# A change to a kernel

A Trainium2 kernel in raw Bass. Each change is traced through the code before it is run; then its result is given, and at the end why.

## The inputs

The reference program's inputs, by name, type and shape:

~~~text
x: float32 [10000, 512]
src: int32 [5000]
dst: int32 [5000]
edge_attr_64: float32 [5000, 64]
L0_gnn_W_e: float32 [64, 512]
L0_gnn_b_e: float32 [512]
L0_gnn_W1: float32 [512, 1024]
L0_gnn_b1: float32 [1024]
L0_gnn_g1: float32 [1024]
L0_gnn_beta1: float32 [1024]
L0_gnn_W2: float32 [1024, 512]
L0_gnn_b2: float32 [512]
L0_gnn_g2: float32 [512]
L0_gnn_beta2: float32 [512]
L0_gnn_eps: float32 []
L0_ffn_controller: float32 [512, 16, 4]
L0_ffn_f1: float32 [512, 16, 4, 32]
L0_ffn_f2: float32 [16, 4, 32, 512]
~~~

## The kernel

This version passes the check below. Parts that the changes do not touch are left out, as marked.

~~~python
import numpy as np
import concourse.bass as bass
from concourse import mybir
from contextlib import ExitStack
F32 = mybir.dt.float32
F32R = mybir.dt.float32r
I32 = mybir.dt.int32
ALU = mybir.AluOpType
ACT = mybir.ActivationFunctionType
AX = mybir.AxisListType
N, H = 10000, 512
E, ED = 5000, 64
P = 128
KH = H // P
# ... lines 15 to 26 stand in the diff
RT = CW // SUB
GT = 16
NE, NS, FF = 16, 4, 32
ES = NE * NS
GB = P // GT
TB = 8
BW = TB * P
NB = -(-N // BW)
F2P = 4
QB = ES // GT
UB = 3
def wait_apart(eng, met, *waits):
    found = [(sem, value if isinstance(value, int) else eng.to_reg(value)) for sem, value in waits]
# ... lines 40 to 335 stand in the diff
    dve.wait_ge(hi_done, k + 1)
    nc_v.tensor_tensor(lo[:, k, :], whole[:, k, :], hi[:, k, :].bitcast(F32), ALU.subtract).then_inc(lo_done, 1)
def product(nc, out, w_hi, w_lo, a_hi, a_lo, chunks, m, ready=None):
    cols = slice(m * P, (m + 1) * P)
    for k in range(chunks):
        if ready:
            ready(k)
        nc.tensor.matmul(out, w_hi[:, k, cols], a_hi[:, k, :], start=(k == 0), stop=False)
        nc.tensor.matmul(out, w_hi[:, k, cols], a_lo[:, k, :], start=False, stop=False)
        last = nc.tensor.matmul(out, w_lo[:, k, cols], a_hi[:, k, :], start=False, stop=(k == chunks - 1))
    return last
def gnn_up(nc, sem, psum, ident, mhalf, x, agg, w1, vec, h1T, stats1, W2, w2):
    with ExitStack() as ctx:
        def sb(name, shape, dt=F32):
            return ctx.enter_context(nc.sbuf_tensor(name, shape, dt))
        whi, wlo = w1["hi"], w1["lo"]
        b1c, epsc, ope = vec["b1"], vec["eps"], sb("one_plus_eps", [P, 1])
        xt = [sb(f"xt{i}", [P, SUB, H]) for i in range(2)]
        at = [sb(f"at{i}", [P, SUB, H]) for i in range(2)]
        ht = sb("ht", [P, SUB, H])
        st = sb("st", [P, SUB, 6])
        mv = sb("mv", [P, SUB, 2])
        ve, rs, rse = sb("ve", [P, SUB]), sb("rs", [P, SUB]), sb("rse", [P, SUB])
        hhi = [sb(f"hhi{i}", [P, KH, CW], F32R) for i in range(2)]
        hlo = [sb(f"hlo{i}", [P, KH, CW], F32R) for i in range(2)]
        h1o = [sb(f"h1o{i}", [P, KF, CW]) for i in range(2)]
        tb, mb = psum[0:KH], psum[4:8]
        w2ld, w2h, w2l = sem("w2_loaded"), sem("w2_hi_done"), sem("w2_lo_done")
# ... lines 364 to 367 left out
        bst, bag, vpe, rst, rsd = sem("xstats"), sem("xmeanvar"), sem("xvar_eps"), sem("xrstd"), sem("xrstd_eps")
        opr = sem("ope_ready")
        nrm, hrd = sem("x_normalized"), sem("h_ready")
        tpr, hir, lor = sem("h_transposed"), sem("h_hi_ready"), sem("h_lo_ready")
        mmr, evr, str_ = sem("h1_psum"), sem("h1_evicted"), sem("h1_stats")
        def span(c):
            return bass.ds(c * CW, CW)
        def chunks(eng, body):
            body(1, 1)
            body(2, 0)
            with eng.Fori(1, (NCH - 2) // 2) as it:
# ... lines 379 to 381 left out
        def static(c, least):
            return isinstance(c, int) and c < least
        with nc.Block() as block:
            @block.sync
            def _(sp):
                def load(c, b):
                    if not static(c, 2):
                        sp.wait_ge(hrd, (c - 1) * SUB)
                    for table, to, done in ((x, xt, ldx), (agg, at, lda)):
                        rows = table[span(c), :].rearrange("(j p) h -> p j h", p=RT)
                        for p0, p1 in ((0, RT // 16 * 16), (RT // 16 * 16, RT)):
                            sp.dma_start(to[b][p0:p1, :, :], rows[p0:p1]).then_inc(done[b], 16)
                def store(c, b):
                    sp.wait_ge(evr, (c + 1) * KF)
                    sp.dma_start(h1T[:, :, span(c)].rearrange("m p n -> p m n"), h1o[b][:, :, :]).then_inc(sto[b], 16)
                load(0, 0)
                load(1, 1)
                sp.dma_start(w2["whole"][:, :, :], W2.rearrange("(k p) n -> p k n", p=P)).then_inc(w2ld, 16)
                load(2, 0)
                store(0, 0)
                with sp.Fori(0, (NCH - 4) // 2) as it:
                    load(it * 2 + 3, 1)
                    store(it * 2 + 1, 1)
                    load(it * 2 + 4, 0)
                    store(it * 2 + 2, 0)
                load(NCH - 1, 1)
                store(NCH - 3, 1)
                store(NCH - 2, 0)
                for m in range(0, KF, 2):
                    sp.wait_ge(evr, (NCH - 1) * KF + m + 2)
                    sp.dma_start(h1T[m:m + 2, :, span(NCH - 1)].rearrange("m p n -> p m n"), h1o[1][:, m:m + 2, :])\
# ... lines 413 to 417 left out
            def _(pool):
                def root(c, b):
                    pool.wait_ge(vpe, c + 1)
                    nc.gpsimd.tensor_tensor(rs[0:RT, :], ve[0:RT, :], mhalf[0:RT, 0:SUB], ALU.pow).then_inc(rst, 1)
                root(0, 0)
                def body(c, b):
                    root(c, b)
                    if isinstance(c, int) and c <= 2:
                        half = range((c - 1) * KF // 2, c * KF // 2)
                        pool.wait_ge(w2ld, 16)
                        for k in half:
                            nc.gpsimd.tensor_copy(w2["hi"][:, k, :], w2["whole"][:, k, :]).then_inc(w2h, 1)
                        for k in half:
                            pool.wait_ge(w2h, k + 1)
                            nc.gpsimd.tensor_tensor(w2["lo"][:, k, :], w2["whole"][:, k, :],
                                                    w2["hi"][:, k, :].bitcast(F32), ALU.subtract).then_inc(w2l, 1)
# ... lines 434 to 436 left out
            def _(dve):
                nc.vector.tensor_scalar_add(ope[:, :], epsc[:, :], 1.0).then_inc(opr, 1)
                dve.wait_ge(opr, 1)
                def prepare(c, b):
                    dve.wait_ge(ldx[b], (c - b) * 16 + 32)
                    for j in range(SUB):
                        nc.vector.bn_stats(st[0:RT, j, :], xt[b][0:RT, j, :]).then_inc(bst, 1)
                    for j in range(SUB):
                        wait_apart(dve, (opr, 1), (bst, c * SUB + j + 1))
                        nc.vector.bn_aggr(mv[0:RT, j, :], st[0:RT, j, :]).then_inc(bag, 1)
                    dve.wait_ge(bag, c * SUB + SUB)
                    nc.vector.tensor_scalar_add(ve[0:RT, :], mv[0:RT, :, 1], EPS).then_inc(vpe, 1)
                    dve.wait_ge(rst, c + 1)
                    nc.vector.tensor_scalar(rse[0:RT, :], rs[0:RT, :], ope[0:RT, 0:1], None, ALU.mult).then_inc(rsd, 1)
                    dve.wait_ge(rsd, c + 1)
                    if not static(c, 1):
                        dve.wait_ge(tpr, c * KH)
                    for j in range(SUB):
                        nc.vector.tensor_scalar(ht[0:RT, j, :], xt[b][0:RT, j, :], mv[0:RT, j, 0:1], rse[0:RT, j:j + 1],
                                                ALU.subtract, ALU.mult).then_inc(nrm, 1)
                    dve.wait_ge(lda[b], (c - b) * 16 + 32)
                    for j in range(SUB):
                        dve.wait_ge(nrm, c * SUB + j + 1)
                        nc.vector.tensor_tensor(ht[0:RT, j, :], ht[0:RT, j, :], at[b][0:RT, j, :], ALU.add).then_inc(hrd, 1)
                def low(c, b):
                    if not static(c, 2):
                        dve.wait_ge(mmr, (c - 1) * KF)
                    for k in range(KH):
                        dve.wait_ge(hir, c * KH + k + 1)
                        nc.vector.tensor_tensor(hlo[b][:, k, :], tb[k][:, 0:CW], hhi[b][:, k, :].bitcast(F32),
                                                ALU.subtract).then_inc(lor, 1)
                def stats(c, b, m0, m1):
                    for m in range(m0, m1):
                        dve.wait_ge(evr, c * KF + m + 1)
                        nc.vector.bn_stats(stats1[:, m, bass.ds(c * 6, 6)], h1o[b][:, m, :]).then_inc(str_, 1)
# ... lines 472 to 482 left out
            def _(act):
                def high(c, b):
                    if not static(c, 2):
                        act.wait_ge(mmr, (c - 1) * KF)
                    for k in range(KH):
                        act.wait_ge(tpr, c * KH + k + 1)
                        nc.scalar.activation(hhi[b][:, k, :], tb[k][:, 0:CW], ACT.Copy).then_inc(hir, 1)
                def evict(c, b, m0, m1):
# ... lines 491 to 496 left out
                    for m in range(m0, m1):
                        act.wait_ge(mmr, c * KF + m + 1)
                        nc.scalar.activation(h1o[b][:, m, :], mb[m % 4][:, 0:CW], ACT.Identity,
                                             bias=b1c[:, m:m + 1]).then_inc(evr, 1)
# ... lines 501 to 508 left out
            def _(pe):
                def turn(c, b):
                    if static(c, 1):
                        for j in range(SUB):
                            pe.wait_ge(hrd, j + 1)
                            for k in range(KH):
                                last = nc.tensor.transpose(tb[k][:, j * RT:(j + 1) * RT],
                                                           ht[0:RT, j, k * P:(k + 1) * P], ident[0:RT, 0:RT])
                                if j == SUB - 1:
                                    last.then_inc(tpr, 1)
                        return
                    pe.wait_ge(hrd, (c + 1) * SUB)
                    pe.wait_ge(lor, c * KH)
                    for k in range(KH):
                        for j in range(SUB):
                            last = nc.tensor.transpose(tb[k][:, j * RT:(j + 1) * RT], ht[0:RT, j, k * P:(k + 1) * P],
                                                       ident[0:RT, 0:RT])
                        last.then_inc(tpr, 1)
# ... lines 527 to 541 left out
    agr, vpe, rst, scr, tmr, shr = sems
# ... lines 543 to 552 left out
def gnn_down(nc, sem, psum, mhalf, h1T, vec, w2, h2T, stats1, stats2):
    with ExitStack() as ctx:
        def sb(name, shape, dt=F32):
            return ctx.enter_context(nc.sbuf_tensor(name, shape, dt))
        whi, wlo = w2["hi"], w2["lo"]
        b2c, gc, bc = vec["b2"], vec["g1"], vec["beta1"]
        mv, ve, rs = sb("mv1", [P, KF, 2]), sb("ve1", [P, KF]), sb("rs1", [P, KF])
        sc, sh = sb("scale1", [P, KF]), sb("shift1", [P, KF])
        h1 = [sb(f"h1in{i}", [P, KF, CW]) for i in range(2)]
        aw = sb("a_whole", [P, KF, CW])
# ... lines 563 to 588 left out
                def load(c, b):
                    if not static(c, 2):
                        sp.wait_ge(hir, (c - 1) * KF)
                    sp.dma_start(h1[b][:, :, :], h1T[:, :, span(c)].rearrange("m p n -> p m n")).then_inc(ldh[b], 16)
# ... lines 593 to 684 left out
def mixture(nc, sem, psum, ident, mhalf, x, h2T, x1d, vec, controller, f1, f2, out, stats2):
    with ExitStack() as ctx:
        def sb(name, shape, dt=F32):
            return ctx.enter_context(nc.sbuf_tensor(name, shape, dt))
# ... lines 689 to 701 left out
        st, mv = sb("st2", [P, 6]), sb("mvx", [P, 2])
        ve, rs = sb("vex", [P, 1]), sb("rsx", [P, 1])
        xn = sb("xn2", [P, H])
# ... lines 705 to 732 left out
        bst, bag, vpe, rst = sem("x1_stats"), sem("x1_meanvar"), sem("x1_var_eps"), sem("x1_rstd")
        xnr, xhr, xlr, t2, xTr = sem("xn2_ready"), sem("xn2_hi_r"), sem("xn2_lo_r"), sem("xn2_transposed"), sem("xn2T_ready")
# ... lines 735 to 758 left out
        def exists(k, j):
            return k is not None and not (isinstance(k, int) and k == NB - 1 and j >= TB)
# ... lines 761 to 814 left out
        with nc.Block() as block:
# ... lines 816 to 942 left out
                def normalize(k, j):
                    t = k * TB + j
                    dve.wait_ge(rst, t + 1)
                    if not static(t, 1):
                        dve.wait_ge(t2, t)
                        dve.wait_ge(xlr, t)
                    nc.vector.tensor_scalar(xn[:, :], x1[j % 2][:, :], mv[:, 0:1], rs[:, 0:1],
                                            ALU.subtract, ALU.mult).then_inc(xnr, 1)
# ... lines 951 to 1072 left out
            def _(pe):
                def turn_g(k, kb, j, rowed):
# ... lines 1075 to 1080 left out
                    for c in range(KH):
                        last = nc.tensor.transpose(bA[:, c * P:(c + 1) * P],
                                                   gT[:, c, (j % 2) * P:(j % 2 + 1) * P], ident[:, :])
                    last.then_inc(t1, 1)
                def turn_x(k, j):
# ... lines 1086 to 1089 left out
                    for c in range(KH):
                        last = nc.tensor.transpose(bB[:, c * P:(c + 1) * P], xn[:, c * P:(c + 1) * P], ident[:, :])
                    last.then_inc(t2, 1)
                def logits(k, j):
# ... lines 1094 to 1100 left out
                    for c in range(KH):
                        last = nc.tensor.matmul(bL, cts[:, c, :], xT[:, c, :], start=(c == 0), stop=(c == KH - 1))
                    last.then_inc(lgp, 1)
                def turn_p(k, j):
# ... lines 1105 to 1107 left out
                    nc.tensor.transpose(bP, pn[j % 2][:, :].bitcast(F32), ident[0:ES, 0:ES]).then_inc(ptp, 1)
# ... lines 1109 to 1124 left out
                def rows(k, kb, j, turned):
                    if k is not None:
                        pe.wait_ge(x1r, k * TB + turned)
                    if not static(kb * TB + j, 1):
                        pe.wait_ge(rr, kb * TB + j)
                    pe.wait_ge(pTr, kb * TB + j + 1)
                    for b in range(QB):
                        last = nc.tensor.matmul(bA[:, b * P:(b + 1) * P], rep[:, b * P:(b + 1) * P], pT[:, j, :],
                                                start=True, stop=True)
                    last.then_inc(rp, 1)
                def inter(kb, u):
# ... lines 1136 to 1143 left out
                    for i in range(NS):
                        e = 4 * b + i
                        last = nc.tensor.matmul(bI[u % UB][32 * i:32 * i + 32, :],
                                                ibd[:, e, j, :, :].rearrange("p s g -> p (s g)"), f2s[:, e, :],
                                                start=True, stop=True)
                    last.then_inc(ip, 1)
# ... lines 1150 to 1159 left out
                def inner(k, h):
# ... lines 1161 to 1164 left out
                    for e in range(8 * h, 8 * h + 8):
                        for c in range(KH):
                            for s in range(NS):
                                es = e * NS + s
                                last = nc.tensor.matmul(
# ... lines 1170 to 1172 left out
                    last.then_inc(inp, 1)
                def body(k, kb):
                    turned, rowed = (0 if static(k, 1) else 2), 0
                    for what, n in schedule(k, kb):
# ... lines 1177 to 1189 left out
                        if what == "rows":
                            rows(k, kb, n, turned)
# ... lines 1192 to 1202 left out
def gnn_mixture(nc, x, src, dst, edge_attr, W_e, b_e, W1, b1, g1, beta1, W2, b2, g2, beta2, eps,
                controller, f1, f2, out):
    agg = nc.dram_tensor("aggregate", [N + TRASH, H], F32, kind="Internal").ap()
    h1T = nc.dram_tensor("h1T", [KF, P, N], F32, kind="Internal").ap()
    h2T = nc.dram_tensor("h2T", [KH, P, N], F32, kind="Internal").ap()
    x1d = nc.dram_tensor("x1", [NB * BW, H], F32, kind="Internal").ap()
    with ExitStack() as ctx:
        psum = [ctx.enter_context(nc.psum_tensor(f"bank{i}", [P, 512], F32)) for i in range(8)]
        ident = ctx.enter_context(nc.sbuf_tensor("ident", [P, P], F32))
        mhalf = ctx.enter_context(nc.sbuf_tensor("mhalf", [P, KF], F32))
        stats2 = ctx.enter_context(nc.sbuf_tensor("stats2", [P, KH, NCH * 6], F32))
        def sem(name):
            return ctx.enter_context(nc.semaphore(name))
        vectors = {"b1": b1, "g1": g1, "beta1": beta1, "b2": b2, "g2": g2, "beta2": beta2, "eps": eps}
        vec = {name: ctx.enter_context(nc.sbuf_tensor(f"{name}_by_channel", [P, max(v.shape[0] // P, 1)], F32))
               for name, v in vectors.items()}
        identity = sem("identity_ready")
        with nc.Block() as block:
            @block.gpsimd
            def _(pool):
                nc.gpsimd.memset(ident[:, :], 0.0).then_inc(identity, 1)
                pool.wait_ge(identity, 1)
                nc.gpsimd.affine_select(out=ident[:, :], in_=ident[:, :], compare_op=ALU.not_equal, fill=1.0,
                                        base=0, pattern=[[-1, P]], channel_multiplier=1).then_inc(identity, 1)
                pool.wait_ge(identity, 2)
                nc.gpsimd.memset(mhalf[:, :], -0.5).then_inc(identity, 1)
                pool.wait_ge(identity, 3)
            @block.tensor
            def _(pe):
                pe.wait_ge(identity, 3)
        with nc.sbuf_tensor("stats1", [P, KF, NCH * 6], F32) as stats1, ExitStack() as second:
            def split_buffers(ctx, name, chunks, width):
                return {part: ctx.enter_context(nc.sbuf_tensor(f"{name}_{part}", [P, chunks, width], F32R))
                        for part in ("hi", "lo")}
            w2 = split_buffers(second, "w2", KF, H)
            with ExitStack() as first:
                w1 = split_buffers(first, "w1", KH, F)
# ... lines 1240 to 1246 stand in the diff
_INS = ["x", "src", "dst", "edge_attr_64", "L0_gnn_W_e", "L0_gnn_b_e", "L0_gnn_W1", "L0_gnn_b1", "L0_gnn_g1",
        "L0_gnn_beta1", "L0_gnn_W2", "L0_gnn_b2", "L0_gnn_g2", "L0_gnn_beta2", "L0_gnn_eps", "L0_ffn_controller",
        "L0_ffn_f1", "L0_ffn_f2"]
def kernel(**inputs):
    import concourse.bacc as _bacc
    from concourse.bass_utils import run_bass_kernel_spmd as _run
    nc = _bacc.Bacc("TRN2", target_bir_lowering=False, num_devices=1)
    arrays, args = {}, []
    for name in _INS:
        a = np.ascontiguousarray(inputs[name])
        if a.ndim == 0:
            a = a.reshape(1)
        arrays[f"in_{name}"] = a
        args.append(nc.dram_tensor(f"in_{name}", a.shape, mybir.dt.from_np(a.dtype), kind="ExternalInput").ap())
    args.append(nc.dram_tensor("out_0", (N, H), F32, kind="ExternalOutput").ap())
    gnn_mixture(nc, *args)
    r = _run(nc, [arrays], core_ids=[0])
    return r.results[0]["out_0"]
~~~

## The check

Each version is built for the chip and then run in the instruction-level simulator with its race detector on. The run must end, and the outputs must be finite and agree with the reference within bounds. A version can fail by a data race, a semaphore race, a deadlock, NaN or inf, wrong values, a read of memory that it has not written, or a refusal by the build. The simulator fills memory that was never written with NaN and refuses most reads of bytes that still belong to an earlier tile.

## Change 1, to the kernel above

~~~diff
--- before.py
+++ after.py
@@ -15,12 +15,13 @@
 F = 2 * H
 KF = F // P
 EPS = 1e-5
-PAIRS = -(-E // (2 * P))
-ER = E - (PAIRS * 2 - 1) * P
-PU = 4
-ROOTS = 3
+EP, ET = 125, 40
+EW = 4
+EN = ET // EW
+XW, EARLY = 3, 2
 ZQ = 3
-TRASH = 2 * P
+ZC = 2048
+TRASH = EW * P
 CW = 500
 NCH = N // CW
 SUB = 4
@@ -40,296 +41,274 @@
     eng.wait_ge(*met)
     for sem, value in found:
         eng.wait_ge(sem, value)
-def edge_aggregate(nc, sem, psum, ident, x, src, dst, edge_attr, W_e, b_e, agg, W1, w1, vectors, vec):
+def edge_aggregate(nc, sem, psum, ident, x, src, dst, edge_attr, W_e, b_e, agg, W1, w1, vectors, vec, w2):
     with ExitStack() as ctx:
         def sb(name, shape, dt=F32):
             return ctx.enter_context(nc.sbuf_tensor(name, shape, dt))
-        def buffers(name, shape, dt=F32, n=PU):
-            return [sb(f"{name}{i}", shape, dt) for i in range(n)]
-        zeros = sb("zeros", [P, 2048])
+        zeros = sb("zeros", [P, ZC])
         web = sb("web", [ED + 1, H])
-        before = sb("before", [P, 2, 2 * P])
-        trash = sb("trash", [P, 2])
-        mhalf = sb("mhalf_e", [P, 2])
-        eaT = sb("eaT", [ED + 1, PU, 2 * P])
-        dcol, scol = buffers("dcol", [P, 2], I32, PU + 1), buffers("scol", [P, 2], I32, PU + 1)
-        drow, ea = buffers("drow", [P, 2 * P], I32, PU + 1), buffers("ea", [P, 2, ED], F32, PU + 1)
-        xg = buffers("xg", [P, 2, H])
-        dcolf, cnt, away = buffers("dcolf", [P, 2]), buffers("cnt", [P, 2]), buffers("away", [P, 2])
-        sel, scr = buffers("sel", [P, 2, 2 * P]), sb("scr", [P, 2, 2 * P])
-        idx = buffers("idx", [P, 2], I32)
-        st, mv = buffers("est", [P, 2, 6]), buffers("emv", [P, 2, 2])
-        ve, rs, nb = buffers("eve", [P, 2]), buffers("ers", [P, 2]), buffers("enb", [P, 2])
-        xn, pre = buffers("exn", [P, 2, H]), buffers("pre", [P, 2, H])
-        msg, comb = buffers("msg", [P, 2, H]), buffers("comb", [P, 2, H])
-        tp, emb, cps = psum[0:2], psum[2:6], psum[6:8]
+        before = sb("before", [P, EW * EP])
+        trash, mhalf = sb("trash", [P, EW]), sb("mhalf_e", [P, EW])
+        scol, dcol = sb("scol", [EP, ET], I32), sb("dcol", [EP, ET], I32)
+        drow = sb("drow", [P, E], I32)
+        ea = sb("ea", [EP, ET, ED])
+        drowf = [sb(f"drowf{i}", [P, EW * EP]) for i in range(2)]
+        dcolf, cnt = sb("dcolf", [P, ET]), sb("cnt", [P, ET])
+        away, gone = sb("away", [P, ET]), sb("gone", [P, ET])
+        idx = sb("idx", [EP, ET], I32)
+        eaT = sb("eaT", [ED + 1, 2, EW * EP])
+        xg = sb("xg", [P, XW * EW, H])
+        st, mv = sb("est", [P, ET, 6]), sb("emv", [P, ET, 2])
+        ve, rs, nb = sb("eve", [P, ET]), sb("ers", [P, ET]), sb("enb", [P, ET])
+        sel = [[sb(f"sel{i}_{j}", [P, (j + 1) * EP], F32R) for j in range(EW)] for i in range(2)]
+        scr = [sb(f"scr{j}", [P, (j + 1) * EP]) for j in range(EW)]
+        comb = sb("comb", [EP, 2 * EW, H])
+        mhi, mlo = w2["hi"], w2["lo"]
+        tp, emb, cps = psum[0:2], psum[2:5], psum[5:8]
         wld, const = sem("edge_w_loaded"), sem("edge_const")
         zeroed = [sem(f"zeroed{i}") for i in range(ZQ)]
-        vld = sem("vectors_loaded")
-        w1ld, w1h, w1l = sem("w1_loaded"), sem("w1_hi_done"), sem("w1_lo_done")
-        ld = [sem(f"edge_loaded{i}") for i in range(PU + 1)]
-        gat = [sem(f"rows_gathered{i}") for i in range(PU)]
+        vld, w1ld, w1h, w1l = sem("vectors_loaded"), sem("w1_loaded"), sem("w1_hi_done"), sem("w1_lo_done")
+        lds, ldd, ldr, lde = sem("src_loaded"), sem("dst_loaded"), sem("dst_row_loaded"), sem("attr_loaded")
+        gat = [sem(f"rows_gathered{i}") for i in range(XW)]
         sca = sem("rows_added")
-        dcf, sl, ct, aw, ix = sem("dstf"), sem("sel_ready"), sem("cnt_ready"), sem("away_ready"), sem("idx_ready")
+        zr, dcf, drf, sl, ct = sem("zeros_ready"), sem("dstf"), sem("dst_row_f"), sem("sel_ready"), sem("cnt_ready")
+        aw, gn, ix = sem("away_ready"), sem("gone_ready"), sem("idx_ready")
         bst, bag, vpe, rst, nbr = sem("estats"), sem("emeanvar"), sem("evar_eps"), sem("erstd"), sem("emean_rstd")
-        xnr, prr, msr = sem("exn_ready"), sem("pre_ready"), sem("msg_ready")
+        prr, msr, mhr, mlr = sem("pre_ready"), sem("msg_ready"), sem("msg_hi_ready"), sem("msg_lo_ready")
         tpr, etr, emr, cpr, cbr = sem("ea_transposed"), sem("eaT_ready"), sem("emb_ready"), sem("comb_psum"), sem("comb_ready")
-        CONST = 10
-        LOADS = 7 * 16
+        CONST = 6
         flat = agg.rearrange("a b -> (a b)").rearrange("(p c) -> p c", p=P)
         cols = flat.shape[1]
-        pieces = [(c, min(c + 2048, cols)) for c in range(0, cols, 2048)]
-        TURNS = PAIRS // PU
-        def pair_of(it, u):
-            it, u = it + u // PU, u % PU
-            return it * PU + u, u, it
-        def inputs(g, u):
-            return PU if isinstance(g, int) and g == PAIRS - 1 else u
-        def loaded(g, u, it):
-            return (ld[PU], LOADS) if inputs(g, u) == PU else (ld[u], (it + 1) * LOADS)
-        def turns(eng, turn):
-            turn(0)
-            with eng.Fori(1, TURNS - 2) as it:
-                turn(it)
-            turn(TURNS - 2)
-            turn(TURNS - 1)
-        def exists(it, u):
-            return not isinstance(it, int) or it * PU + u < PAIRS
-        def from_(g, least):
-            return not isinstance(g, int) or g >= least
-        def all_zero(eng):
-            for i in range(ZQ):
-                eng.wait_ge(zeroed[i], 16 * len(pieces[i::ZQ]))
-        def load(eng, it, u):
-            g, u, it = pair_of(it, u)
-            i, e0 = inputs(g, u), g * 2 * P
-            if i == u and from_(g, PU):
-                wait_apart(eng, (const, CONST), (ix, 2 * (g - PU + 1)), (gat[u], it * 32), (tpr, g - PU + 1))
-            rows = (P, P) if i == u else (P, ER)
-            for j, p in enumerate(rows):
-                span = bass.ds(e0 + j * P, p)
-                eng.dma_start(scol[i][0:p, j:j + 1], src[span].rearrange("(p a) -> p a", a=1)).then_inc(ld[i], 16)
-                eng.dma_start(dcol[i][0:p, j:j + 1], dst[span].rearrange("(p a) -> p a", a=1)).then_inc(ld[i], 16)
-                eng.dma_start(ea[i][0:p, j, :], edge_attr[span, :]).then_inc(ld[i], 16)
-            eng.dma_start(drow[i][:, 0:sum(rows)], dst[bass.ds(e0, sum(rows))].rearrange("(a p) -> a p", a=1)
-                          .to_broadcast([P, sum(rows)])).then_inc(ld[i], 16)
+        pieces = [(c, min(c + ZC, cols)) for c in range(0, cols, ZC)]
+        def window(w):
+            return range(w * EW, (w + 1) * EW)
+        def slot(t):
+            return t % (XW * EW)
         with nc.Block() as block:
             @block.sync
             def _(sp):
+                sp.dma_start(scol[:, :], src.rearrange("(p i) -> p i", i=ET)).then_inc(lds, 16)
+                sp.dma_start(dcol[:, :], dst.rearrange("(p i) -> p i", i=ET)).then_inc(ldd, 16)
+                sp.dma_start(drow[:, :], dst.rearrange("(a e) -> a e", a=1).to_broadcast([P, E])).then_inc(ldr, 16)
+                attr = edge_attr.rearrange("(p i) d -> p i d", i=ET)
+                for p0, p1 in ((0, EP // 16 * 16), (EP // 16 * 16, EP)):
+                    sp.dma_start(ea[p0:p1, :, :], attr[p0:p1]).then_inc(lde, 16)
                 sp.dma_start(web[0:ED, :], W_e).then_inc(wld, 16)
                 sp.dma_start(web[ED:ED + 1, :], b_e.rearrange("(a n) -> a n", a=1)).then_inc(wld, 16)
-                sp.wait_ge(const, 1)
+                sp.wait_ge(zr, 1)
                 for i, (c0, c1) in enumerate(pieces):
                     if i >= ZQ:
                         sp.wait_ge(zeroed[i % ZQ], 16 * (i // ZQ))
                     sp.dma_start(flat[:, c0:c1], zeros[:, 0:c1 - c0]).then_inc(zeroed[i % ZQ], 16)
-                sp.wait_ge(const, CONST)
-                load(sp, TURNS - 1, PU - 1)
-                def turn(it):
-                    for u in range(PU):
-                        if exists(it, u + PU + 1):
-                            load(sp, it, u + PU)
-                    if isinstance(it, int) and it == 0:
-                        sp.dma_start(w1["whole"][:, :, :], W1.rearrange("(k p) n -> p k n", p=P)).then_inc(w1ld, 16)
-                        with nc.allow_non_contiguous_dma(reason="vectors by channel"):
-                            for name in ("b1", "g1", "beta1", "b2", "g2", "beta2"):
-                                sp.dma_start(vec[name][:, :], vectors[name].rearrange("(m p) -> p m", p=P)).then_inc(vld, 16)
-                        sp.dma_start(vec["eps"][:, :], vectors["eps"].rearrange("(a n) -> a n", a=1).to_broadcast([P, 1]))\
-                            .then_inc(vld, 16)
-                turns(sp, turn)
+                for i in range(ZQ):
+                    sp.wait_ge(zeroed[i], 16 * len(pieces[i::ZQ]))
+                sp.dma_start(w1["whole"][:, :, :], W1.rearrange("(k p) n -> p k n", p=P)).then_inc(w1ld, 16)
+                with nc.allow_non_contiguous_dma(reason="vectors by channel"):
+                    for name in ("b1", "g1", "beta1", "b2", "g2", "beta2"):
+                        sp.dma_start(vec[name][:, :], vectors[name].rearrange("(m p) -> p m", p=P)).then_inc(vld, 16)
+                sp.dma_start(vec["eps"][:, :], vectors["eps"].rearrange("(a n) -> a n", a=1).to_broadcast([P, 1]))\
+                    .then_inc(vld, 16)
                 sp.wait_ge(vld, 16 * len(vec))
-                sp.wait_ge(sca, 32 * PAIRS)
-                all_zero(sp)
+                sp.wait_ge(sca, 16 * ET)
             @block.scalar
             def _(act):
-                def attributes(it, u):
-                    g, u, it = pair_of(it, u)
-                    act.wait_ge(tpr, g + 1)
-                    if from_(g, PU):
-                        act.wait_ge(emr, 2 * (g - PU + 1))
-                    nc.scalar.activation(eaT[0:ED, u, :], tp[u % 2][0:ED, 0:2 * P], ACT.Copy).then_inc(etr, 1)
-                def normalize(it, u):
-                    g, u, it = pair_of(it, u)
-                    act.wait_ge(nbr, g + 1)
-                    if from_(g, PU):
-                        act.wait_ge(prr, 2 * (g - PU + 1))
-                    for j in range(2):
-                        nc.scalar.activation(xn[u][:, j, :], xg[u][:, j, :], ACT.Identity, bias=nb[u][:, j:j + 1],
-                                             scale=rs[u][:, j:j + 1]).then_inc(xnr, 1)
-                def turn(it):
-                    for u in range(PU):
-                        g, _, _ = pair_of(it, u)
-                        if exists(it, u + 1):
-                            attributes(it, u + 1)
-                        for j in range(2):
-                            act.wait_ge(prr, 2 * g + j + 1)
-                            if from_(g, PU) and j == 0:
-                                act.wait_ge(cpr, 2 * (g - PU + 1))
-                            nc.scalar.activation(msg[u][:, j, :], pre[u][:, j, :], ACT.Relu).then_inc(msr, 1)
-                        if exists(it, u + 1):
-                            normalize(it, u + 1)
-                        for j in range(2):
-                            act.wait_ge(cpr, 2 * g + j + 1)
-                            if from_(g, PU) and j == 0:
-                                act.wait_ge(sca, (g - PU + 1) * 32)
-                            nc.scalar.activation(comb[u][:, j, :], cps[j][:, :], ACT.Copy).then_inc(cbr, 1)
-                for u in range(PU):
-                    load(act, 0, u)
+                def rows(w):
+                    act.wait_ge(ldr, 16)
+                    if w >= 2:
+                        act.wait_ge(sl, EW * (w - 1))
+                    nc.scalar.activation(drowf[w % 2][:, :].rearrange("p (i q) -> p i q", q=EP),
+                                         drow[:, :].rearrange("p (q i) -> p i q", i=ET)[:, w * EW:(w + 1) * EW, :],
+                                         ACT.Copy).then_inc(drf, 1)
+                def attributes(w):
+                    act.wait_ge(tpr, w + 1)
+                    if w >= 2:
+                        act.wait_ge(emr, EW * (w - 1))
+                    nc.scalar.activation(eaT[0:ED, w % 2, :], tp[w % 2][0:ED, 0:EW * EP], ACT.Copy).then_inc(etr, 1)
+                def messages(w):
+                    for t in window(w):
+                        s = slot(t)
+                        act.wait_ge(prr, t + 1)
+                        nc.scalar.activation(xg[0:EP, s, :], xg[0:EP, s, :], ACT.Relu, bias=nb[0:EP, t:t + 1]).then_inc(msr, 1)
+                        act.wait_ge(msr, t + 1)
+                        if w >= 2:
+                            act.wait_ge(cpr, EW * (w - 1))
+                        nc.scalar.activation(mhi[0:EP, t % (2 * EW), :], xg[0:EP, s, :], ACT.Copy).then_inc(mhr, 1)
+                def collect(w):
+                    if w >= 2:
+                        act.wait_ge(sca, 16 * EW * (w - 1))
+                    for t in window(w):
+                        act.wait_ge(cpr, t + 1)
+                        nc.scalar.activation(comb[:, t % (2 * EW), :], cps[t % 3][0:EP, :], ACT.Copy).then_inc(cbr, 1)
+                rows(0)
+                rows(1)
                 act.wait_ge(const, CONST)
-                attributes(0, 0)
-                normalize(0, 0)
-                turns(act, turn)
+                attributes(0)
+                for w in range(EN):
+                    if w + 2 < EN:
+                        rows(w + 2)
+                    if w + 1 < EN:
+                        attributes(w + 1)
+                    messages(w)
+                    if w >= 1:
+                        collect(w - 1)
+                collect(EN - 1)
             @block.gpsimd
             def _(pool):
-                nc.gpsimd.memset(zeros[:, :], 0.0).then_inc(const, 1)
-                nc.gpsimd.memset(before[:, :, :], 1.0).then_inc(const, 1)
-                pool.wait_ge(const, 2)
-                nc.gpsimd.affine_select(out=before[:, :, :], in_=before[:, :, :], compare_op=ALU.is_gt, fill=0.0,
-                                        base=0, pattern=[[P, 2], [-1, 2 * P]], channel_multiplier=1).then_inc(const, 1)
-                nc.gpsimd.iota(trash[:, :], pattern=[[P, 2]], base=N, channel_multiplier=1,
+                nc.gpsimd.memset(before[:, :], 1.0).then_inc(const, 1)
+                pool.wait_ge(const, 1)
+                nc.gpsimd.affine_select(out=before[:, :], in_=before[:, :], compare_op=ALU.is_gt, fill=0.0,
+                                        base=(EW - 1) * EP, pattern=[[-1, EW * EP]], channel_multiplier=1).then_inc(const, 1)
+                nc.gpsimd.iota(trash[:, :], pattern=[[P, EW]], base=N, channel_multiplier=1,
                                allow_small_or_imprecise_dtypes=True).then_inc(const, 1)
-                nc.gpsimd.iota(dcol[PU][:, :], pattern=[[P, 2]], base=N, channel_multiplier=1).then_inc(const, 1)
-                nc.gpsimd.iota(drow[PU][:, :], pattern=[[1, 2 * P]], base=N, channel_multiplier=0).then_inc(const, 1)
-                nc.gpsimd.memset(scol[PU][:, :], 0).then_inc(const, 1)
-                nc.gpsimd.memset(ea[PU][:, :, :], 0.0).then_inc(const, 1)
-                pool.wait_ge(const, 8)
                 nc.gpsimd.memset(mhalf[:, :], -0.5).then_inc(const, 1)
-                pool.wait_ge(const, 9)
+                pool.wait_ge(const, 4)
                 nc.gpsimd.memset(eaT[ED:ED + 1, :, :], 1.0).then_inc(const, 1)
+                pool.wait_ge(const, 5)
+                nc.gpsimd.memset(cnt[:, :], 0.0).then_inc(const, 1)
                 pool.wait_ge(const, CONST)
-                def gather(it, u):
-                    g, u, it = pair_of(it, u)
-                    free = [(xnr, 2 * (g - PU + 1))] if from_(g, PU) else []
-                    wait_apart(pool, (const, CONST), loaded(g, u, it), *free)
-                    for j in range(2):
+                def gather(w):
+                    if w >= XW:
+                        pool.wait_ge(mhr, EW * (w - XW + 1))
+                        pool.wait_ge(mlr, EW * (w - XW + 1))
+                    for t in window(w):
                         nc.gpsimd.indirect_dma_start(
-                            out=xg[u][:, j, :], out_offset=None, in_=x, in_offset=bass.IndirectOffsetOnAxis(
-                                ap=scol[inputs(g, u)][:, j:j + 1], axis=0)).then_inc(gat[u], 16)
-                def root(it, u):
-                    g, u, it = pair_of(it, u)
-                    pool.wait_ge(vpe, g + 1)
-                    nc.gpsimd.tensor_tensor(rs[u][:, :], ve[u][:, :], mhalf[:, :], ALU.pow).then_inc(rst, 1)
-                def scatter(it, u):
-                    g, u, it = pair_of(it, u)
-                    earlier = [(sca, g * 32)] if from_(g, 1) else []
-                    wait_apart(pool, (const, CONST), (cbr, 2 * (g + 1)), *earlier)
-                    for j in range(2):
+                            out=xg[0:EP, slot(t), :], out_offset=None, in_=x, in_offset=bass.IndirectOffsetOnAxis(
+                                ap=scol[:, t:t + 1], axis=0)).then_inc(gat[w % XW], 16)
+                def root(w):
+                    a, b = w * EW, (w + 1) * EW
+                    pool.wait_ge(vpe, w + 1)
+                    nc.gpsimd.tensor_tensor(rs[0:EP, a:b], ve[0:EP, a:b], mhalf[0:EP, :], ALU.pow).then_inc(rst, 1)
+                def scatter(w):
+                    pool.wait_ge(ix, w + 1)
+                    if w >= 1:
+                        pool.wait_ge(sca, 16 * EW * w)
+                    for t in window(w):
+                        pool.wait_ge(cbr, t + 1)
                         nc.gpsimd.indirect_dma_start(
-                            out=agg, out_offset=bass.IndirectOffsetOnAxis(ap=idx[u][:, j:j + 1], axis=0),
-                            in_=comb[u][:, j, :], in_offset=None, compute_op=ALU.add).then_inc(sca, 16)
-                for u in range(PU):
-                    gather(0, u)
-                    if 1 <= u <= ROOTS:
-                        root(0, u - 1)
-                all_zero(pool)
-                def turn(it):
-                    for u in range(PU):
-                        scatter(it, u)
-                        if exists(it, u + PU):
-                            gather(it, u + PU)
-                        if exists(it, u + ROOTS):
-                            root(it, u + ROOTS)
-                turns(pool, turn)
+                            out=agg, out_offset=bass.IndirectOffsetOnAxis(ap=idx[:, t:t + 1], axis=0),
+                            in_=comb[:, t % (2 * EW), :], in_offset=None, compute_op=ALU.add).then_inc(sca, 16)
+                pool.wait_ge(lds, 16)
+                for w in range(XW):
+                    gather(w)
+                for w in range(XW):
+                    root(w)
+                for w in range(XW, XW + EARLY):
+                    gather(w)
+                    root(w)
+                for i in range(ZQ):
+                    pool.wait_ge(zeroed[i], 16 * len(pieces[i::ZQ]))
+                for w in range(EN):
+                    scatter(w)
+                    if w + XW + EARLY < EN:
+                        gather(w + XW + EARLY)
+                        root(w + XW + EARLY)
             @block.vector
             def _(dve):
+                nc.vector.memset(zeros[:, :], 0.0).then_inc(zr, 1)
+                dve.wait_ge(ldd, 16)
+                nc.vector.tensor_copy(dcolf[0:EP, :], dcol[:, :]).then_inc(dcf, 1)
+                dve.wait_ge(dcf, 1)
                 dve.wait_ge(const, CONST)
-                def front(it, u):
-                    g, u, it = pair_of(it, u)
-                    i = inputs(g, u)
-                    dve.wait_ge(*loaded(g, u, it))
-                    if from_(g, PU):
-                        dve.wait_ge(sca, (g - PU + 1) * 32)
-                        dve.wait_ge(cpr, 2 * (g - PU + 1))
-                    nc.vector.tensor_copy(dcolf[u][:, :], dcol[i][:, :]).then_inc(dcf, 1)
-                    dve.wait_ge(dcf, g + 1)
-                    for j in range(2):
-                        nc.vector.tensor_scalar(sel[u][:, j, :], drow[i][:, :], dcolf[u][:, j:j + 1], None,
-                                                ALU.is_equal).then_inc(sl, 1)
-                    nc.vector.tensor_tensor(away[u][:, :], trash[:, :], dcolf[u][:, :], ALU.subtract).then_inc(aw, 1)
-                    for j in range(2):
-                        wait_apart(dve, (const, CONST), (sl, 2 * g + j + 1))
-                        nc.vector.tensor_tensor_reduce(out=scr[:, j, :], in0=sel[u][:, j, :], in1=before[:, j, :],
-                                                       scale=1.0, scalar=0.0, op0=ALU.mult, op1=ALU.max,
-                                                       accum_out=cnt[u][:, j:j + 1]).then_inc(ct, 1)
-                    dve.wait_ge(gat[u], (it + 1) * 32)
-                    for j in range(2):
-                        nc.vector.bn_stats(st[u][:, j, :], xg[u][:, j, :]).then_inc(bst, 1)
-                    dve.wait_ge(aw, g + 1)
-                    for j in range(2):
-                        dve.wait_ge(ct, 2 * g + j + 1)
-                        nc.vector.scalar_tensor_tensor(out=idx[u][:, j:j + 1], in0=away[u][:, j:j + 1],
-                                                       scalar=cnt[u][:, j:j + 1], in1=dcolf[u][:, j:j + 1],
-                                                       op0=ALU.mult, op1=ALU.add).then_inc(ix, 1)
-                    for j in range(2):
-                        wait_apart(dve, (const, CONST), (bst, 2 * g + j + 1))
-                        nc.vector.bn_aggr(mv[u][:, j, :], st[u][:, j, :]).then_inc(bag, 1)
-                    dve.wait_ge(bag, 2 * (g + 1))
-                    nc.vector.tensor_scalar_add(ve[u][:, :], mv[u][:, :, 1], EPS).then_inc(vpe, 1)
-                def shift(it, u):
-                    g, u, it = pair_of(it, u)
-                    dve.wait_ge(rst, g + 1)
-                    nc.vector.scalar_tensor_tensor(out=nb[u][:, :], in0=mv[u][:, :, 0], scalar=-1.0, in1=rs[u][:, :],
+                def matches(w):
+                    a, b = w * EW, (w + 1) * EW
+                    dve.wait_ge(drf, w + 1)
+                    if w >= 2:
+                        dve.wait_ge(cpr, EW * (w - 1))
+                    for t in window(w):
+                        i = t % EW
+                        nc.vector.tensor_scalar(sel[w % 2][i][0:EP, :], drowf[w % 2][0:EP, 0:(i + 1) * EP],
+                                                dcolf[0:EP, t:t + 1], None, ALU.is_equal).then_inc(sl, 1)
+                    nc.vector.tensor_tensor(away[0:EP, a:b], trash[0:EP, :], dcolf[0:EP, a:b], ALU.subtract).then_inc(aw, 1)
+                    for t in window(w):
+                        i = t % EW
+                        dve.wait_ge(sl, t + 1)
+                        nc.vector.tensor_tensor_reduce(out=scr[i][0:EP, :], in0=sel[w % 2][i][0:EP, :].bitcast(F32),
+                                                       in1=before[0:EP, (EW - 1 - i) * EP:EW * EP], scale=1.0, scalar=0.0,
+                                                       op0=ALU.mult, op1=ALU.max, accum_out=cnt[0:EP, t:t + 1]).then_inc(ct, 1)
+                    dve.wait_ge(aw, w + 1)
+                    dve.wait_ge(ct, b)
+                    nc.vector.tensor_tensor(gone[0:EP, a:b], away[0:EP, a:b], cnt[0:EP, a:b], ALU.mult).then_inc(gn, 1)
+                    dve.wait_ge(gn, w + 1)
+                    nc.vector.tensor_tensor(idx[:, a:b], gone[0:EP, a:b], dcolf[0:EP, a:b], ALU.add).then_inc(ix, 1)
+                def statistics(w):
+                    a, b = w * EW, (w + 1) * EW
+                    dve.wait_ge(gat[w % XW], 16 * EW * (w // XW + 1))
+                    for t in window(w):
+                        nc.vector.bn_stats(st[0:EP, t, :], xg[0:EP, slot(t), :]).then_inc(bst, 1)
+                    for t in window(w):
+                        dve.wait_ge(bst, t + 1)
+                        nc.vector.bn_aggr(mv[0:EP, t, :], st[0:EP, t, :]).then_inc(bag, 1)
+                    dve.wait_ge(bag, b)
+                    nc.vector.tensor_scalar_add(ve[0:EP, a:b], mv[0:EP, a:b, 1], EPS).then_inc(vpe, 1)
+                def combine(w):
+                    a, b = w * EW, (w + 1) * EW
+                    dve.wait_ge(rst, w + 1)
+                    nc.vector.scalar_tensor_tensor(out=nb[0:EP, a:b], in0=mv[0:EP, a:b, 0], scalar=-1.0, in1=rs[0:EP, a:b],
                                                    op0=ALU.mult, op1=ALU.mult).then_inc(nbr, 1)
-                def add(it, u):
-                    g, u, it = pair_of(it, u)
-                    for j in range(2):
-                        dve.wait_ge(xnr, 2 * g + j + 1)
-                        dve.wait_ge(emr, 2 * g + j + 1)
-                        if from_(g, PU) and j == 0:
-                            dve.wait_ge(msr, 2 * (g - PU + 1))
-                        nc.vector.tensor_tensor(pre[u][:, j, :], xn[u][:, j, :], emb[2 * (u % 2) + j][:, :],
-                                                ALU.add).then_inc(prr, 1)
-                def turn(it):
-                    for u in range(PU):
-                        if exists(it, u + 1):
-                            shift(it, u + 1)
-                        add(it, u)
-                        if exists(it, u + 2):
-                            front(it, u + 2)
-                    if isinstance(it, int) and it == TURNS - 2:
-                        dve.wait_ge(w1ld, 16)
-                        for k in range(KH):
-                            split_weight(nc.vector, w1["whole"], w1["hi"], w1["lo"], w1h, w1l, k)
-                front(0, 0)
-                front(0, 1)
-                shift(0, 0)
-                turns(dve, turn)
+                    dve.wait_ge(nbr, w + 1)
+                    for t in window(w):
+                        dve.wait_ge(emr, t + 1)
+                        nc.vector.scalar_tensor_tensor(out=xg[0:EP, slot(t), :], in0=xg[0:EP, slot(t), :],
+                                                       scalar=rs[0:EP, t:t + 1], in1=emb[t % 3][0:EP, :],
+                                                       op0=ALU.mult, op1=ALU.add).then_inc(prr, 1)
+                    if w >= 2:
+                        dve.wait_ge(cpr, EW * (w - 1))
+                    for t in window(w):
+                        dve.wait_ge(mhr, t + 1)
+                        nc.vector.tensor_tensor(mlo[0:EP, t % (2 * EW), :], xg[0:EP, slot(t), :],
+                                                mhi[0:EP, t % (2 * EW), :].bitcast(F32), ALU.subtract).then_inc(mlr, 1)
+                matches(0)
+                statistics(0)
+                for w in range(EN):
+                    if w + 1 < EN:
+                        matches(w + 1)
+                        statistics(w + 1)
+                    combine(w)
+                dve.wait_ge(w1ld, 16)
+                for k in range(KH):
+                    split_weight(nc.vector, w1["whole"], w1["hi"], w1["lo"], w1h, w1l, k)
                 dve.wait_ge(w1l, KH)
             @block.tensor
             def _(pe):
-                def embed(it, u):
-                    g, u, it = pair_of(it, u)
-                    free = [(etr, g - 1)] if from_(g, 2) else []
-                    wait_apart(pe, (const, CONST), loaded(g, u, it), *free)
-                    for j in range(2):
-                        last = nc.tensor.transpose(tp[u % 2][0:ED, j * P:(j + 1) * P], ea[inputs(g, u)][:, j, :],
-                                                   ident[:, :])
+                def turn(w):
+                    if w >= 2:
+                        pe.wait_ge(etr, w - 1)
+                    for t in window(w):
+                        j = t % EW
+                        last = nc.tensor.transpose(tp[w % 2][0:ED, j * EP:(j + 1) * EP], ea[:, t, :], ident[0:EP, 0:EP])
                     last.then_inc(tpr, 1)
-                    pe.wait_ge(etr, g + 1)
-                    if from_(g, 2):
-                        pe.wait_ge(prr, 2 * (g - 1))
-                    for j in range(2):
-                        nc.tensor.matmul(emb[2 * (u % 2) + j][:, :], eaT[:, u, j * P:(j + 1) * P], web[:, :],
+                def embed(w):
+                    pe.wait_ge(etr, w + 1)
+                    for t in window(w):
+                        j = t % EW
+                        if t >= 3:
+                            pe.wait_ge(prr, t - 2)
+                        nc.tensor.matmul(emb[t % 3][0:EP, :], eaT[:, w % 2, j * EP:(j + 1) * EP], web[:, :],
                                          start=True, stop=True).then_inc(emr, 1)
-                def combine(it, u):
-                    g, u, it = pair_of(it, u)
-                    pe.wait_ge(msr, 2 * (g + 1))
-                    for j in range(2):
-                        if from_(g, 1):
-                            pe.wait_ge(cbr, 2 * (g - 1) + j + 1)
-                        for i in range(2):
-                            last = nc.tensor.matmul(cps[j][:, :], sel[u][:, i, j * P:(j + 1) * P], msg[u][:, i, :],
-                                                    start=(i == 0), stop=(i == 1))
+                def add_up(w):
+                    pe.wait_ge(mlr, EW * (w + 1))
+                    for t in window(w):
+                        j = t % EW
+                        if t >= 3:
+                            pe.wait_ge(cbr, t - 2)
+                        for i in range(j, EW):
+                            s = (w % 2) * EW + i
+                            pick = sel[w % 2][i][0:EP, j * EP:(j + 1) * EP]
+                            nc.tensor.matmul(cps[t % 3][0:EP, :], pick, mhi[0:EP, s, :], start=(i == j), stop=False)
+                            last = nc.tensor.matmul(cps[t % 3][0:EP, :], pick, mlo[0:EP, s, :], start=False,
+                                                    stop=(i == EW - 1))
                         last.then_inc(cpr, 1)
-                def turn(it):
-                    for u in range(PU):
-                        if exists(it, u + 1):
-                            embed(it, u + 1)
-                        combine(it, u)
+                pe.wait_ge(lde, 32)
+                turn(0)
                 pe.wait_ge(wld, 32)
                 pe.wait_ge(const, CONST)
-                embed(0, 0)
-                turns(pe, turn)
+                for w in range(EN):
+                    if w + 1 < EN:
+                        turn(w + 1)
+                    embed(w)
+                    if w >= 1:
+                        add_up(w - 1)
+                add_up(EN - 1)
 def split_weight(dve, whole, hi, lo, hi_done, lo_done, k):
     nc_v = dve
     nc_v.tensor_copy(hi[:, k, :], whole[:, k, :]).then_inc(hi_done, 1)
@@ -1240,7 +1219,7 @@
                 whole = first.enter_context(nc.sbuf_tensor("weight_whole", [P, KH * F], F32))
                 w1["whole"] = whole[:, :].rearrange("p (k n) -> p k n", k=KH)
                 w2["whole"] = whole[:, :].rearrange("p (k n) -> p k n", k=KF)
-                edge_aggregate(nc, sem, psum, ident, x, src, dst, edge_attr, W_e, b_e, agg, W1, w1, vectors, vec)
+                edge_aggregate(nc, sem, psum, ident, x, src, dst, edge_attr, W_e, b_e, agg, W1, w1, vectors, vec, w2)
                 gnn_up(nc, sem, psum, ident, mhalf, x, agg, w1, vec, h1T, stats1, W2, w2)
             gnn_down(nc, sem, psum, mhalf, h1T, vec, w2, h2T, stats1, stats2)
         mixture(nc, sem, psum, ident, mhalf, x, h2T, x1d, vec, controller, f1, f2, out, stats2)
~~~

### Trace

Step 1. The diff in order.
- Constants: PAIRS, ER, PU, ROOTS go. EP=125, ET=40, EW=4, EN=10, XW=3, EARLY=2, ZC=2048 and TRASH=512 arrive.
- Signature: `edge_aggregate` gains `w2`; its `hi` and `lo` become message slots.
- Buffers: whole-table `scol`, `dcol`, `drow`, `ea`; twelve `xg` slots; F32R `sel`; eight `comb` slots. Banks: `tp` 0-1, `emb` 2-4, `cps` 5-7.
- Semaphores: new loads, `zr`, `drf`, `gn`, `mhr`, `mlr`; CONST=6.
- All five queue bodies are rewritten with static loops, over windows in all but sync's. The call site passes `w2`.

Step 2. Space. New locals: zeros 8192, web 2048, before 2000, drow 20000, ea 10240, drowf 4000, eaT 4000, xg 24576, sel 10000, scr 5000, comb 16384, small ones about 2900; roughly 109 KB. Outer tensors: w1 and w2 parts 65536, whole 16384, stats1 3840, stats2 1920, ident and vectors about 700; roughly 88 KB. The sum is near 197.7 KB of about 213 KB, so it fits with more than 5 KiB spare.

Step 3. Are the constants ready at CONST? Pool increments: memset `before` 1, affine_select 2, iota 3, `mhalf` 4, `eaT` row 5, `cnt` 6. The count is 6 and matches. `before` keeps c < 375+p. Its slice for tile i starts at (3-i)*125, leaving c' < i*125+p, which is exactly "earlier in the window".

Step 4. Are scatter targets unique? An edge with an earlier equal goes to trash row N+p+128*j, j in 0..3, at most N+508, inside 512 rows. A first occurrence in tile j gets the sum over tiles i>=j through `range(j, EW)`, which covers all equal edges. Windows are kept apart by `pool.wait_ge(sca, 16 * EW * w)`. Nothing repeats within a window.

Step 5. Gather semaphores. Windows 0 and 3 share `gat[0]`. `gather(3)` waits `mhr` 4 and `mlr` 4, both later than the DVE wait on `gat[0]` 64. No mixed increments can meet that wait. `lde` is waited at 32 for its two DMAs, `lds`, `ldd` and `ldr` at 16 for one each.

Step 6. Operands. `pick` is [125,125] F32R, `mhi[0:EP, s, :]` is [125,512] F32R, and the output has 512 columns in one bank. Both F32R sources are written as F32R by DVE or ACT before use. The transposes put 4*125=500 columns into one bank. The DVE `combine` takes one PSUM input, `emb`, with its others in SBUF. Whether an odd stationary column count suits float32r, the Skill does not say.

Step 7. PE queue by hand.
- Before the loop: `turn(0)`.
- w=0: `turn(1)`, `embed(0)`.
- w=1: `turn(2)`, `embed(1)`, then `add_up(0)`, from `if w >= 1: add_up(w - 1)`.

`embed(0)`: t=0..2 have no `prr` wait; t=3 has `pe.wait_ge(prr, t - 2)`, prr>=1. `embed(1)`: t=4 wants 2, t=5 wants 3, t=6 wants 4, t=7 wants 5. The fourth tile of a window reuses the bank of that same window's first tile, because `emb` has three banks and the window four tiles.

Step 8. DVE queue by hand.
- Before the loop: `matches(0)`, `statistics(0)`.
- w=0: `matches(1)`, `statistics(1)`, `combine(0)`.
- w=1: `matches(2)`, `statistics(2)`, `combine(1)`.

`matches(0)` and `matches(1)` skip the guard. `matches(2)` has `if w >= 2: dve.wait_ge(cpr, EW * (w - 1))`, cpr>=4. `combine(0)` raises `prr` to 1..4; the fifth increment is tile 4 in `combine(1)`.

Step 9. Does window 0 itself move? DVE `combine(0)` needs rst 1. Pool does `root(0)` after vpe 1 from `statistics(0)`, and that follows the gathers. ACT: `rows(0)`, `rows(1)`, `attributes(0)`, `rows(2)` with sl>=4, `attributes(1)` with tpr>=2, `messages(0)`. PE gives tpr 2 in `turn(1)` before `embed(0)`. Tile 0 gets emr 1, prr 1 follows, PE writes t=3, and prr reaches 4. The mhr and mlr loop finishes with mlr=4. Pool stops at `root(2)`, waiting vpe 3, and that is harmless so far.

Step 10. Window 1. Can PE pass t=7 of `embed(1)`? `turn(2)` needs etr 1, present. `embed(1)` needs etr 2, present from `attributes(1)`. Tiles 4, 5 and 6 go out with prr=4. Tile 7 waits for prr>=5. Only `combine` increments `prr`, and the fifth comes from `combine(1)`. DVE reaches that only past `matches(2)`, which waits cpr>=4. Only `add_up` increments `cpr`, and `add_up(0)` stands behind `embed(1)` on PE. PE waits for DVE and DVE for PE.

Step 11. Could another queue break the ring? ACT goes on to `rows(3)` with sl>=8, met by `matches(1)`, then `attributes(2)` with tpr>=3 and emr>=4, met. `messages(1)` then waits prr 5 and stops. Pool is at `root(2)`, with vpe 3 behind `matches(2)`. Sync finishes its loads and stops at `sca` 640. None of them increments `prr` or `cpr`. The reordering that the Skill grants TensorE pulls only weight loads ahead; its matmuls stay in program order, so `add_up(0)` cannot overtake.

Step 12. Remaining places. `tp` reuse is closed by `etr, w - 1`, `eaT` reuse by `emr`, `comb` reuse by `sca` in `collect`, `cps` reuse by `pe.wait_ge(cbr, t - 2)`. In the ring of `cps` banks, add_up's fourth tile needs cbr of its first, which ACT gives in `collect` after `messages` of the next window. That would stretch the same dependence, but it is never reached. `mlo` reuse is guarded by `cpr` in `combine`. No race is seen before the stop.

Step 13. Weighing. The ring of step 10 uses fixed counts and holds on every schedule: PE at prr>=5, DVE at cpr>=4. The only thing that could come earlier is a build refusal over an F32R shape, for which no printed line gives grounds. The forecast is a deadlock in the second window of `edge_aggregate`.

Verdict before the run: it deadlocks (chance of passing: 3 in 100).

### Result

The version deadlocked.

~~~text
DeadlockException: Deadlock detected!
simulate(): machine quiescent with 65 timeline(s) still parked — deadlock:
  core 0 I-1426: parked on SemWait { wait: SyncWait { sync_type: semaphore, id: 131, ant_name: Some("pre_ready"), wait_mode: sem_ge_imm, wait_value: Some(5), wait_reg: None }, receive_overhead_ns: 29 }
  core 0 I-1440: parked 
~~~

## Trying a fix

Step 10 holds: I-1426, parked on `pre_ready` at 5, is PE before tile 7; the line for I-1440 is cut. `combine(w)` must precede `matches(w + 1)`. The same slip in Pool puts `scatter(0)` behind `root(4)`; `EARLY = 1` frees it.

~~~diff
--- before.py
+++ after.py
@@ -19,5 +19,5 @@
 EW = 4
 EN = ET // EW
-XW, EARLY = 3, 2
+XW, EARLY = 3, 1
 ZQ = 3
 ZC = 2048
@@ -261,8 +261,8 @@
                 statistics(0)
                 for w in range(EN):
+                    combine(w)
                     if w + 1 < EN:
                         matches(w + 1)
                         statistics(w + 1)
-                    combine(w)
                 dve.wait_ge(w1ld, 16)
                 for k in range(KH):
~~~

`combine(1)` now needs no `cpr`, so tile 7 proceeds and `add_up(0)` follows. With `EARLY = 2`, `root(4)` needs cpr 12, tile 11 needs cbr 9, and `collect(2)` needs sca 64 from `scatter(0)`. With 1, `root(w + 3)` needs `collect(w + 1)`, which needs only `scatter(w - 1)`. Buffers and guards stay. The risk is an unseen fault in code never reached, such as the float32r sums; passing is likely. Chance of passing: 85 in 100.

The patched version passed the check.

The pass confirms the two hunks together, in the simulator (not run on a chip). The `EARLY` hunk was not tested alone. By the code, the second hunk opens the ring of step 10 and the first opens the one through `root(4)`. They give up `matches(w + 1)` and `statistics(w + 1)` ahead of `combine(w)`, and one early window.

"I-1426 ... is PE" is unproven: `messages(1)` on ACT also waits prr 5. "must precede" is too wide: `matches(1)` has no cpr wait. "needs only `scatter(w - 1)`" is false: `collect` also waits `cpr`.

## Why change 1 failed

In one queue, a wait for a buffer to be free must not stand ahead of a producer that the consumer which frees the buffer needs first. The rule comes from the code: each queue meets its fixed counts in program order, and the Trainium skill's page on TensorE keeps matmuls in that order. Before the change, four `sel` buffers, four `emb` banks for two pairs, and `add(it, u)` ahead of `front(it, u + 2)` protected these lines. A chip would hang too (not run), since the counts hold on every schedule.

The trace in hindsight. The forecast was right, and by the true cause; step 10 decided it. The value 5 alone does not name the queue, since step 11 has ACT stop at the same count.

Step 6 left open whether an odd float32r column count is legal. The patched version keeps those shapes, so this build and simulator accept them; the chip is not run. Step 12 saw that `add_up(0)` needs cbr 1 from `collect(0)` after `messages(1)`. The patched version keeps that chain and completes. By the code, the `sca` wait that step 12 names for `comb` also takes part in a second ring while `EARLY` is 2, one that the first stop would hide; no run showed it. The patched version adds no buffer to the space of step 2 and builds.

To carry over. When loops over queues are software-pipelined with fixed semaphore counts, walk the second and third trips of each queue together, and the later trips where a prologue runs ahead: a buffer-reuse wait placed ahead of a producer closes a ring if the consumer that frees the buffer is issued after a wait on that producer. Compare the tiles per window with the PSUM banks in rotation, since a shortage there can make one window wait on itself.
